# A change to a kernel

A Trainium2 kernel in raw Bass. Each change is traced through the code before it is run; then its result is given, and at the end why.

## The inputs

From the reference program:

~~~python
kernel_name = 'mk_perceiver_d2_seqx_r8_276f8c'
~~~

The reference program's inputs, by name, type and shape:

~~~text
x: float32 [8, 64, 512]
ctx_4096: float32 [8, 1601, 512]
L0_xattn_Wq: float32 [512, 4096]
L0_xattn_bq: float32 [4096]
L0_xattn_Wkv: float32 [512, 2048]
L0_xattn_bkv: float32 [2048]
L0_xattn_Wo: float32 [4096, 512]
L0_xattn_bo: float32 [512]
L0_attn_W_in: float32 [2048, 512]
L0_attn_conv_w: float32 [1024, 4]
L0_attn_conv_b: float32 [1024]
L0_attn_W_x: float32 [64, 1024]
L0_attn_W_dt: float32 [1024, 32]
L0_attn_b_dt: float32 [1024]
L0_attn_A_log: float32 [1024, 16]
L0_attn_D: float32 [1024]
L0_attn_W_out: float32 [512, 1024]
L0_ffn_weight: float32 [512, 512]
L0_ffn_bias: float32 [512]
L1_attn_wq: float32 [512, 512]
L1_attn_wk: float32 [512, 512]
L1_attn_wv: float32 [512, 512]
L1_attn_wo: float32 [512, 512]
L1_ffn_w_gate: float32 [8, 170, 64]
L1_ffn_w_up: float32 [8, 170, 64]
L1_ffn_w_down: float32 [8, 64, 170]
~~~

## The kernel

This version passes the check below. Parts that the changes do not touch are left out, as marked.

~~~python
from contextlib import ExitStack
import numpy as np
import concourse.bass as bass
from concourse import mybir
from concourse.alu_op_type import AluOpType as ALU
F32 = mybir.dt.float32
F32R = mybir.dt.float32r
ACT = mybir.ActivationFunctionType
AX_X = mybir.AxisListType.X
AX_XY = mybir.AxisListType.XY
P = 128
class Scope:
# ... lines 13 to 22 left out
    def sb(self, name, shape, dt=F32):
        return self.stack.enter_context(self.nc.sbuf_tensor(f"{self.name}_{name}", shape, dt))
# ... lines 25 to 31 left out
def apart(eng, passed):
    eng.sem_inc(passed, 1)
# ... lines 34 to 44 left out
        _, _, KC, self.S = ctx_t.shape
# ... lines 46 to 95 left out
class OutputInputs:
    def __init__(self, scope, context, early, o_dram, wo):
        B, _, _, GL = o_dram.shape
        G, H = wo.shape[2:]
# ... lines 100 to 109 left out
def cross_attention(nc, context, early, following, wk, wv, bk, bv, ident, ones, q_dram, o_dram):
    B, _, KC, S = context.ctx_t.shape
    NKV = wk.shape[0]
    D = wk.shape[3]
    NQ = q_dram.shape[3]
    NU = NQ // P
    SE, TILES = context.SE, context.TILES
    NC = -(-S // P)
    NG = -(-NC // 2)
    NT = len(TILES)
    SCALE = float(D) ** -0.5
    PIECES = [(0, 2), (2, 4), (4, 6), (6, NG)]
    NP = len(PIECES)
    NSLOT = 3
    def rows(c):
        return min(P, S - c * P)
    KV_TILES = NKV * NT + NKV // 2 * NG
    def key_at(j):
        return j // 2 * (2 * NT + NG) + j % 2 * NT
    def value_at(j):
        return key_at(j - j % 2) + 2 * NT
    def unit(b, j):
# ... lines 132 to 138 stand in the diff
            group(B - 1, j, True)
        tail(B - 1)
    def has_keys(j, last):
        return not (last and j == NKV - 1)
    with Scope(nc, "xa") as sc:
        ctx_hi, ctx_lo = context.hi, context.lo
        wk_raw, wk_hi, wk_lo = early.wk_raw, early.wk_hi, early.wk_lo
        wv_raw, wv_hi, wv_lo = early.wv_raw, early.wv_hi, early.wv_lo
        q_raw = sc.sb("q_raw", [P, 2, NQ])
        q_hi, q_lo = sc.sb("q_hi", [P, 2, NQ], F32R), sc.sb("q_lo", [P, 2, NQ], F32R)
        k_hi, k_lo = sc.sb("k_hi", [P, SE], F32R), sc.sb("k_lo", [P, SE], F32R)
# ... lines 150 to 156 stand in the diff
        o_sb = sc.sb("o_sb", [P, 2, NQ])
        bk_sb, bv_sb = sc.sb("bk_sb", [P, NKV]), sc.sb("bv_sb", [P, NKV])
        kv_ps = sc.ps("kv_ps", [P, 2, 512])
        s_ps = sc.ps("s_ps", [P, NSLOT, 512])
        m_ps = sc.ps("m_ps", [P, 2, NQ])
        o_ps = sc.ps("o_ps", [P, 2, 512])
        bias_in = sc.sem("bias_in")
        ctx_in, ctx_hi_set, ctx_lo_set = context.loaded, context.hi_set, context.lo_set
        wk_in, wv_in = early.wk_in, early.wv_in
        q_in = [sc.sem(f"q_in{i}") for i in range(2)]
# ... lines 167 to 170 left out
        s_full, s_free = sc.sem("s_full"), sc.sem("s_free")
        mx_step, mx_set, mt_full, nmx_set, diag_set, bm_full = (
            sc.sem(n) for n in ("mx_step", "mx_set", "mt_full", "nmx_set", "diag_set", "bm_full"))
        sub_set, exp_set, hi_set, sum_part, sum_set, lo_set, lo_dve = (
            sc.sem(n) for n in ("sub_set", "exp_set", "hi_set", "sum_part", "sum_set", "lo_set", "lo_dve"))
        o_full, sum_full, rden_set, on_set, o_free = (
            sc.sem(n) for n in ("o_full", "sum_full", "rden_set", "on_set", "o_free"))
        o_out = [sc.sem(f"o_out{i}") for i in range(2)]
        block = sc.block()
        def scored(j, p):
            a, z = PIECES[p]
            if z < NG:
                return st[:, j % 2, a:z, :, :]
            return st[0:rows(NC - 1), j % 2, a:z, :, 0:1]
        def by_chunk(t, p):
            a, z = PIECES[p]
            if z < NG:
                return t[:, 2 * a:2 * z, :].rearrange("p (g c) q -> p g c q", c=2)
            return t[0:rows(NC - 1), NC - 1:NC, :].unsqueeze(2)
        def d_ps(j, alone=False):
            if alone:
                return m_ps[:, 0, :]
            return o_ps[:, j % 2, NQ:2 * NQ]
        def free_before(b, j, g):
            if g < NSLOT:
                return unit(b, j) * NG + (NSLOT, 1, 2)[g]
            return unit(b, j) * NG + g + 1
        @block.sync
        def _(sp):
            def weights(b, j):
                sp.wait_ge(wk_split, unit(b, j) - 1)
                sp.dma_start(wk_raw[:, j % 2], wk[j % NKV]).then_inc(wk_in[j % 2], 16)
                sp.wait_ge(q_split, unit(b, j) - 1)
# ... lines 204 to 207 left out
            def store(b, j):
                sp.wait_ge(o_free, unit(b, j) + 1)
                apart(sp, passed_sp)
                sp.dma_start(o_dram[b, j], o_sb[:, j % 2]).then_inc(o_out[j % 2], 16)
            def group(b, j, last):
                if not last or j + 2 < NKV:
                    weights(b, j + 2)
                if j == 2 and not last:
# ... lines 216 to 219 left out
                if j == NKV - 2 and not last:
# ... lines 221 to 223 left out
                if j == NKV - 2 and last:
# ... lines 225 to 228 left out
            def first():
# ... lines 230 to 240 left out
        def _(pool):
# ... lines 242 to 248 left out
            def key_weights(b, j):
# ... lines 250 to 253 left out
                pool.wait_ge(s_full, unit(b, j - 1) * NG)
                halves(q_hi[:, j % 2], q_lo[:, j % 2], q_raw[:, j % 2], count(b, j, 1)).then_inc(q_split, 1)
            def value_weights(b, j):
                pool.wait_ge(wv_in, (b * (NKV // 2) + j // 2 + 1) * 16)
                pool.wait_ge(kv_full, b * KV_TILES + value_at(j - 2) + NG)
                halves(wv_hi[:, :, :], wv_lo[:, :, :], wv_raw[:, :, :], count(b, j, 2)).then_inc(wv_split, 1)
            def split_ctx(b, n):
                for t, (c, w) in enumerate(TILES):
                    pool.wait_ge(ctx_in[t], (n + 1) * 16)
                    used = min(NG, -(-(c + w) // (2 * P)))
# ... lines 264 to 269 left out
            def low(b, j, start=0):
                for p in range(start, NP):
                    pool.wait_ge(hi_set, unit(b, j) * NP + p + 1)
                    nc.gpsimd.tensor_tensor(by_chunk(pt_lo, p), scored(j, p).rearrange("p g q c -> p g c q"),
                                            by_chunk(pt_hi, p).bitcast(F32), ALU.subtract).then_inc(lo_set, 1)
            def first():
# ... lines 276 to 279 left out
                nc.gpsimd.memset(st[:, :, NG - 1, :, :], 0.0).then_inc(ready, 1)
                group(0, 0, False)
            def group(b, j, last):
                if not last or j + 2 < NKV:
                    key_weights(b, j + 2)
                low(b, j, 1 if last and j == NKV - 1 else 0)
                if j == NKV - 2 and not last:
                    split_ctx(b, b + 1)
                if j % 2 == 0 and (not last or j + 2 < NKV):
                    value_weights(b, j + 2)
            drive(pool, first, group, lambda b: None)
        @block.tensor
        def _(pe):
            def key_tile(b, j, t):
                c, w = TILES[t]
                n = key_at(j) + t
                if t == 0:
                    pe.wait_ge(wk_split, unit(b, j) + 1)
                if j % NKV == 0:
                    at = b + j // NKV
                    pe.wait_ge(ctx_lo_set, at * NT + t + 1)
                pe.wait_ge(kv_free, b * KV_TILES + n + 1)
                for kc in range(KC):
                    end = product(nc, kv_ps[:, n % 2, 0:w],
                                  (wk_hi[:, j % 2, kc], wk_lo[:, j % 2, kc]),
                                  (ctx_hi[:, kc, c:c + w], ctx_lo[:, kc, c:c + w]), kc == 0, kc == KC - 1)
                end.then_inc(kv_full, 1)
            def value_tile(b, j, g):
                n = value_at(j) + g
                if g == 0:
                    pe.wait_ge(wv_split, b * (NKV // 2) + j // 2 + 1)
                pe.wait_ge(kv_free, b * KV_TILES + n + 1)
                for c in range(2 * g, min(2 * g + 2, NC)):
                    for kc in range(KC):
                        s = slice(c * P, c * P + rows(c))
                        o = (c % 2) * 2 * D
                        end = product(nc, kv_ps[0:rows(c), n % 2, o:o + 2 * D],
                                      (ctx_hi[:, kc, s], ctx_lo[:, kc, s]),
                                      (wv_hi[:, kc, :], wv_lo[:, kc, :]), kc == 0, kc == KC - 1)
                end.then_inc(kv_full, 1)
            def scores(b, j):
                pe.wait_ge(q_split, unit(b, j) + 1)
                seen = -1
                for g in range(NG):
                    pe.wait_ge(s_free, free_before(b, j, g))
                    for c in range(2 * g, min(2 * g + 2, NC)):
                        r = rows(c)
                        t = (c * P + r - 1) // TILES[0][1]
                        if t > seen:
                            pe.wait_ge(kv_free, b * KV_TILES + key_at(j) + t + 3)
                            seen = t
                        s = slice(c * P, c * P + r)
                        o = (c % 2) * NQ
                        end = product(nc, s_ps[0:r, g % NSLOT, o:o + NQ], (k_hi[:, s], k_lo[:, s]),
                                      (q_hi[:, j % 2], q_lo[:, j % 2]), True, True)
                    end.then_inc(s_full, 1)
# ... lines 336 to 349 stand in the diff
                d = slice((j % 2) * D, (j % 2 + 1) * D)
                for p, (a, z) in enumerate(PIECES):
                    if between and p == NP - 1:
                        between()
                    if not alone:
                        pe.wait_ge(lo_set, unit(b, j) * NP + p + 1)
                    elif p == 0:
                        pe.wait_ge(lo_dve, 1)
                    else:
                        pe.wait_ge(lo_set, unit(b, j) * NP + p)
                    for c in range(2 * a, min(2 * z, NC)):
                        r = rows(c)
                        end = product(nc, o_ps[:, j % 2, 0:NQ], (v_hi[0:r, c, d], v_lo[0:r, c, d]),
                                      (pt_hi[0:r, c], pt_lo[0:r, c]), c == 0, c == NC - 1)
                    if alone and p == 1:
                        denominators(b, j, True).then_inc(sum_full, 1)
                if alone:
# ... lines 367 to 369 left out
            def first():
                for t in range(NT):
                    key_tile(0, 0, t)
                pe.wait_ge(ready, 1)
                group(0, 0, False, True)
            def group(b, j, last, alone=False):
                scores(b, j)
                keys = list(range(NT)) if has_keys(j, last) else []
                if j % 2:
                    attend(b, j - 1, lambda: turn_maxima(b, j))
                else:
                    for _ in range(3):
                        key_tile(b, j + 1, keys.pop(0))
                    turn_maxima(b, j)
                if keys:
                    key_tile(b, j + 1, keys.pop(0))
                spread_maxima(b, j)
                for t in keys:
                    key_tile(b, j + 1, t)
                if j % 2 == 0:
                    if not alone:
                        attend(b, j - 1)
                    for g in range(NG):
                        value_tile(b, j, g)
            drive(pe, first, group, lambda b: attend(b, NKV - 1, alone=True))
        @block.scalar
        def _(act):
            def key_tile(b, j, t):
                c, w = TILES[t]
                n = key_at(j) + t
                act.wait_ge(kv_full, b * KV_TILES + n + 1)
                nc.scalar.activation(k_hi[:, c:c + w], kv_ps[:, n % 2, 0:w], ACT.Identity,
                                     bias=bk_sb[:, j % NKV:j % NKV + 1]).then_inc(kv_hi, 1)
            def value_tile(b, j, g):
                n = value_at(j) + g
                act.wait_ge(kv_full, b * KV_TILES + n + 1)
                m = min(2, NC - 2 * g)
                r = rows(2 * g)
                nc.scalar.activation(v_hi[0:r, 2 * g:2 * g + m, :],
                                     kv_ps[0:r, n % 2, 0:m * 2 * D].rearrange("p (c d) -> p c d", c=m),
                                     ACT.Copy).then_inc(kv_hi, 1)
            def copies(b, j, start, until):
                for g in range(start, until):
                    m = min(2, NC - 2 * g)
                    r = rows(2 * g)
                    act.wait_ge(s_full, unit(b, j) * NG + g + 1)
                    nc.scalar.activation(st[0:r, j % 2, g, :, 0:m].rearrange("p q c -> p c q"),
                                         s_ps[0:r, g % NSLOT, 0:m * NQ].rearrange("p (c q) -> p c q", c=m),
                                         ACT.Copy).then_inc(s_free, 1)
            def diagonal(b, j):
                act.wait_ge(nmx_set, unit(b, j) + 1)
                for u in range(NU):
                    end = nc.scalar.activation(diag[:, u * P:(u + 1) * P], ident[:, :], ACT.Copy, scale=nmx[:, u:u + 1])
                end.then_inc(diag_set, 1)
            def exponential(b, j, p):
                t = scored(j, p)
                act.wait_ge(sub_set, unit(b, j) * NP + p + 1)
                nc.scalar.activation(t, t, ACT.Exp, scale=SCALE).then_inc(exp_set, 1)
            def high(b, j, p):
                act.wait_ge(exp_set, unit(b, j) * NP + p + 1)
                act.wait_ge(o_full, unit(b, j) + 1)
                nc.scalar.activation(by_chunk(pt_hi, p), scored(j, p).rearrange("p g q c -> p g c q"),
                                     ACT.Copy).then_inc(hi_set, 1)
            def with_bias(b, j):
                act.wait_ge(on_set, unit(b, j) + 3)
                nc.scalar.activation(o_sb[:, j % 2], o_sb[:, j % 2], ACT.Identity,
                                     bias=bv_sb[:, j:j + 1]).then_inc(o_free, 1)
            def first():
                act.wait_ge(bias_in, 32)
                for t in range(NT):
                    key_tile(0, 0, t)
                group(0, 0, False, True)
            def group(b, j, last, alone=False):
                if j % 2 == 0:
                    copies(b, j, 0, 3)
                    if not alone:
                        high(b, j - 1, 0)
                    copies(b, j, 3, NG)
                    if not alone:
                        high(b, j - 1, 1)
                    key_tile(b, j + 1, 0)
                    if not alone:
                        high(b, j - 1, 2)
                    key_tile(b, j + 1, 1)
                    if not alone:
                        high(b, j - 1, 3)
                    key_tile(b, j + 1, 2)
                    diagonal(b, j)
                    key_tile(b, j + 1, 3)
                    for p in range(NP):
# ... lines 460 to 462 left out
                    value_tile(b, j, 0)
                    if not alone:
# ... lines 465 to 467 left out
                    for g in range(1, NG):
                        value_tile(b, j, g)
                elif has_keys(j, last):
                    copies(b, j, 0, NG)
                    diagonal(b, j)
                    key_tile(b, j + 1, 0)
                    with_bias(b, j - 1)
                    exponential(b, j, 0)
                    key_tile(b, j + 1, 1)
                    exponential(b, j, 1)
                    key_tile(b, j + 1, 2)
                    exponential(b, j, 2)
                    exponential(b, j, 3)
                    key_tile(b, j + 1, 3)
                else:
                    copies(b, j, 0, NG)
                    diagonal(b, j)
# ... lines 485 to 491 stand in the diff
        def _(dve):
            def key_tile(b, j, t):
                c, w = TILES[t]
                n = key_at(j) + t
                dve.wait_ge(kv_hi, b * KV_TILES + n + 1)
                nc.vector.scalar_tensor_tensor(
                    out=k_lo[:, c:c + w], in0=kv_ps[:, n % 2, 0:w], scalar=bk_sb[:, j % NKV:j % NKV + 1],
                    in1=k_hi[:, c:c + w].bitcast(F32), op0=ALU.add, op1=ALU.subtract).then_inc(kv_free, 1)
            def value_tile(b, j, g):
                n = value_at(j) + g
                m = min(2, NC - 2 * g)
                r = rows(2 * g)
                dve.wait_ge(kv_hi, b * KV_TILES + n + 1)
                nc.vector.tensor_tensor(v_lo[0:r, 2 * g:2 * g + m, :],
                                        kv_ps[0:r, n % 2, 0:m * 2 * D].rearrange("p (c d) -> p c d", c=m),
                                        v_hi[0:r, 2 * g:2 * g + m, :].bitcast(F32),
                                        ALU.subtract).then_inc(kv_free, 1)
            def over_chunks(out, j, a, z, op):
# ... lines 510 to 524 stand in the diff
                                        negate=True).then_inc(nmx_set, 1)
            def shifted(b, j, p):
                t = scored(j, p)
                r, g, q, m = t.shape
                dve.wait_ge(bm_full, unit(b, j) + 1)
                nc.vector.tensor_tensor(t, t, m_ps[0:r, 1, :].unsqueeze(1).unsqueeze(3).broadcast_to([r, g, q, m]),
                                        ALU.add).then_inc(sub_set, 1)
# ... lines 532 to 541 stand in the diff
                                        by_chunk(pt_hi, p).bitcast(F32), ALU.subtract).then_inc(lo_dve, 1)
            def normalise(b, j, alone=False):
                n = unit(b, j)
                if alone:
                    dve.wait_ge(sum_full, 1)
                else:
                    dve.wait_ge(o_full, n + 2)
                nc.vector.reciprocal(rden[:, :], d_ps(j, alone)).then_inc(rden_set, 1)
                dve.wait_ge(rden_set, n + 1)
                if alone:
                    dve.wait_ge(o_full, n + 2)
                dve.wait_ge(o_out[j % 2], (b * (NKV // 2) + j // 2 + 1) * 16)
                nc.vector.tensor_tensor(o_sb[:, j % 2], o_ps[:, j % 2, 0:NQ], rden[:, :], ALU.mult).then_inc(on_set, 1)
            def first():
                dve.sem_inc(kv_free, 2)
                dve.sem_inc(s_free, NSLOT)
                dve.sem_inc(on_set, 2)
                dve.sem_inc(o_full, 1)
                dve.sem_inc(o_out[0], 16)
                dve.sem_inc(o_out[1], 16)
                dve.wait_ge(bias_in, 32)
                for t in range(NT):
                    key_tile(0, 0, t)
                dve.wait_ge(ready, 1)
                group(0, 0, False, True)
            def group(b, j, last, alone=False):
# ... lines 568 to 600 stand in the diff
                        shifted(b, j, p)
                    low(b, j, 0)
                    normalise(b, j - 1)
                    summed(b, j, 0)
                    summed(b, j, 1)
            drive(dve, first, group, lambda b: normalise(b, NKV - 1, alone=True))
class Chain:
    def __init__(self, eng, sem, start=0):
        self.eng, self.sem, self.count = eng, sem, start
    def __call__(self, ins):
        self.count += 1
        ins.then_inc(self.sem, 1)
        self.eng.wait_ge(self.sem, self.count)
def layernorm_transposed(nc, name, x_sb, xt_hi, xt_lo, ident, load=None, prepare=None, eps=1e-5):
    _, RT, H = x_sb.shape
    KC = H // P
    with Scope(nc, name) as sc:
        xn = sc.sb("xn", [P, RT, H])
# ... lines 619 to 624 left out
        first = sc.sb("first", [P, 1])
# ... lines 626 to 658 left out
        def _(act):
            act.wait_ge(eps_set, 1)
            nc.scalar.activation(first[:, :], eps_sb[:, :], ACT.Sqrt)
# ... lines 662 to 670 left out
        def _(pe):
            for r in range(RT):
                pe.wait_ge(xn_set, r + 1)
                for k in range(KC):
                    end = nc.tensor.transpose(t_ps[:, r, k * P:(k + 1) * P], xn[:, r, k * P:(k + 1) * P], ident[:, :])
# ... lines 676 to 680 left out
def queries(nc, x_sb, ident, xt_hi, xt_lo, wq, bq, q_dram, context, early):
# ... lines 682 to 684 left out
    B = q_dram.shape[0]
# ... lines 686 to 773 left out
def attention_output(nc, x_sb, early, o_dram, wo, bo):
    B, NKV, D, GL = o_dram.shape
    G, H = wo.shape[2:]
    L = GL // G
    RT = B * L // P
    with Scope(nc, "wo") as sc:
# ... lines 780 to 787 left out
        hi_set, lo_set, used, done, x_set = (sc.sem(n) for n in ("hi_set", "lo_set", "used", "done", "x_set"))
# ... lines 789 to 819 left out
        def _(dve):
# ... lines 821 to 831 left out
            for r in range(RT):
                nc.vector.tensor_tensor(x_sb[:, r, :], x_sb[:, r, :], bo_sb[:, :], ALU.add).then_inc(x_set, 1)
            for r in range(RT):
                dve.wait_ge(done, r + 1)
# ... lines 836 to 838 left out
        def _(pe):
            pe.sem_inc(used, 2)
            def pair(j0, first, last):
                for i in range(2):
                    for g in range(G):
                        pe.wait_ge(lo_set, (j0 + i + 2) * G + g + 1)
                        for r in range(RT):
# ... lines 846 to 850 left out
                            if end_of_all:
                                end.then_inc(done, 1)
# ... lines 853 to 991 left out
def mamba_parameters(nc, ssm_sb, u_sb, w_dt, b_dt, a_log, d_skip, ident, b_all, c_all, dt_sb, dtu, a_sb, dk, work, bc_dram,
# ... lines 993 to 997 left out
    with Scope(nc, "mr") as sc:
# ... lines 999 to 1008 left out
        d_ps = sc.ps("d_ps", [P, 4, 512])
# ... lines 1010 to 1042 left out
        def _(dve):
# ... lines 1044 to 1060 left out
            for c in range(DC):
                dve.wait_ge(d_abs, c + 1)
                nc.vector.tensor_scalar(work[:, c, :], d_ps[:, c % 4, :], bd[:, c:c + 1], 0.0,
                                        ALU.add, ALU.max).then_inc(d_read, 1)
            for c in range(DC):
                dve.wait_ge(d_read, c + 1)
                dve.wait_ge(ln_set, c + 1)
                nc.vector.tensor_tensor(dt_sb[:, c, :], dt_sb[:, c, :], work[:, c, :], ALU.add).then_inc(dt_set, 1)
# ... lines 1069 to 1071 left out
        def _(pe):
# ... lines 1073 to 1078 left out
            for c in range(DC):
# ... lines 1080 to 1083 left out
                nc.tensor.matmul(d_ps[:, c % 4, :], wd_lo[:, cs], n_both[0:RANK, :], start=False, stop=True).then_inc(d_full, 1)
        @block.scalar
        def _(act):
# ... lines 1087 to 1091 left out
            for c in range(DC):
                act.wait_ge(d_full, c + 1)
                nc.scalar.activation(dt_sb[:, c, :], d_ps[:, c % 4, :], ACT.Abs, bias=bd[:, c:c + 1]).then_inc(d_abs, 1)
# ... lines 1095 to 1102 left out
def mamba_scan(nc, u_sb, gate_sb, b_all, c_all, b_in, c_in, dt_sb, dtu, a_sb, dk, d_bu, h_c, w_out, wo_raw, ident):
    DC, R = dt_sb.shape[1:]
    NS = b_all.shape[1]
    DB, HN, B, L = d_bu.shape[1:]
# ... lines 1107 to 1118 left out
    with Scope(nc, "ms") as sc:
# ... lines 1120 to 1189 left out
        def _(dve):
            def output(c):
                dve.wait_ge(y_full, NH * (c + 1))
                nc.vector.scalar_tensor_tensor(out=u_sb[:, c, :], in0=u_sb[:, c, :], scalar=dk[:, c:c + 1],
                                               in1=y_ps[:, c % 2, :], op0=ALU.mult, op1=ALU.add).then_inc(y_out, 1)
            for i in range(STEPS + 1):
                if i < STEPS:
# ... lines 1197 to 1201 left out
                    nc.vector.tensor_tensor_scan(flat(h_c, i % HC) if pooled(i) else h_ps[i % DA][:, :],
                                                 h_ps[i % DA][:, :], flat(d_bu, i % DB), 0.0,
                                                 ALU.mult, ALU.add).then_inc(h_set, 1)
# ... lines 1205 to 1234 left out
def mamba_output(nc, x_sb, y_sb, raw, following):
    DC, R = y_sb.shape[1:]
    H = raw.shape[2]
    RT = R // P
    with Scope(nc, "mo") as sc:
# ... lines 1240 to 1242 left out
        hi_set, lo_set, done = (sc.sem(n) for n in ("hi_set", "lo_set", "done"))
# ... lines 1244 to 1254 left out
        def _(dve):
# ... lines 1256 to 1261 left out
            for r in range(RT):
                dve.wait_ge(done, r + 1)
                nc.vector.tensor_tensor(x_sb[:, r, :], ps[:, r, :], x_sb[:, r, :], ALU.add)
        @block.tensor
        def _(pe):
            for c in range(DC):
                pe.wait_ge(lo_set, c + 1)
                for r in range(RT):
# ... lines 1270 to 1272 left out
                    if c == DC - 1:
                        end.then_inc(done, 1)
def mamba(nc, x_sb, ident, B, w_in, conv_w, conv_b, w_x, w_dt, b_dt, a_log, d_skip, w_out,
          following):
    RT = x_sb.shape[1]
    H = x_sb.shape[2]
# ... lines 1279 to 1303 left out
class TernaryWeights:
    def __init__(self, nc, scope, w, bias):
        self.nc, self.w, self.bias = nc, w, bias
        KC, H = w.shape[1:]
# ... lines 1308 to 1316 left out
    def make(self, dve):
# ... lines 1318 to 1327 left out
        nc.vector.tensor_reduce(part[:, 1:2], neg[:, :, :].rearrange("p k n -> p (k n)"), AX_X,
                                ALU.add).then_inc(self.part_set, 1)
    def totals(self, pe, bank, ones):
        pe.wait_ge(self.part_set, 1)
        self.nc.tensor.matmul(bank[:, 0:2], ones[:, :], self.part[:, :], start=True, stop=True).then_inc(self.tot_full, 1)
# ... lines 1333 to 1341 left out
def ternary_linear(nc, x_sb, xt_hi, xt_lo, weights, ones):
    KC, H = weights.w.shape[1:]
    R = xt_hi.shape[2]
    RT = R // P
    with Scope(nc, "tl") as sc:
# ... lines 1347 to 1349 left out
        bias_in, own, done = (sc.sem(n) for n in ("bias_in", "own", "done"))
# ... lines 1351 to 1356 left out
        def _(dve):
# ... lines 1358 to 1362 left out
            for r in range(RT):
                dve.wait_ge(done, r + 1)
# ... lines 1365 to 1367 left out
        def _(pe):
            weights.totals(pe, tot_ps, ones)
            for r in range(RT):
# ... lines 1371 to 1375 left out
                end.then_inc(done, 1)
def context_attention(nc, x_sb, xt_hi, xt_lo, ctx, ident, c_dram):
    B, S, H = ctx.shape
# ... lines 1379 to 1382 left out
    NC = -(-S // P)
# ... lines 1384 to 1386 left out
    GROUPS = [(c, min(c + 2, NC)) for c in range(0, NC, 2)]
    if S % P and GROUPS[-1][1] - GROUPS[-1][0] > 1:
        GROUPS[-1:] = [(NC - 2, NC - 1), (NC - 1, NC)]
    NG = len(GROUPS)
    LO_DVE = 3
    EARLY = -(-(TILES[1][0] + TILES[1][1]) // P)
    def rows(c):
        return min(P, S - c * P)
# ... lines 1395 to 1415 left out
    with Scope(nc, "ca") as sc:
# ... lines 1417 to 1429 left out
        nat_in = [[sc.sem(f"nat_in{i}_{g}") for g in range(NG)] for i in range(2)]
# ... lines 1431 to 1434 left out
        s_full, s_free, nmax_set, exp_set, pt_full, pt_hi_set, pt_free = (
            sc.sem(n) for n in ("s_full", "s_free", "nmax_set", "exp_set", "pt_full", "pt_hi_set", "pt_free"))
        pv_done, rden_set, prob_set, c_set, pad_set, own = (
            sc.sem(n) for n in ("pv_done", "rden_set", "prob_set", "c_set", "pad_set", "own"))
        x_in = [sc.sem(f"x_in{r}") for r in range(R // P)]
        block = sc.block()
        def loaded(eng, h, i, g):
            eng.wait_ge(nat_in[i % 2][g], (h + i // 2 + 1) * 16)
        def split_done(eng, h, i, g):
            if g < LO_DVE:
                eng.wait_ge(lo_dve, (2 * h + i) * LO_DVE + g + 1)
            else:
                eng.wait_ge(lo_pool, (2 * h + i) * (NG - LO_DVE) + g - LO_DVE + 1)
        @block.sync
        def _(sp):
# ... lines 1450 to 1458 left out
            with sp.Fori(0, (B - 2) // 2) as h:
                for i in range(2):
                    for g, (a, z) in enumerate(GROUPS):
                        sp.wait_ge(t_full, (2 * h + i) * NC + z)
# ... lines 1463 to 1466 left out
        def _(pool):
            def step(h, i, has1, has2):
# ... lines 1469 to 1471 left out
                for g, (a, z) in enumerate(GROUPS):
                    r = rows(a)
                    loaded(pool, h, i, g)
                    pool.wait_ge(pv_done, (2 * h + i) * NG + g + 1)
# ... lines 1476 to 1478 left out
                for g, (a, z) in enumerate(GROUPS):
                    if g >= LO_DVE:
                        r = rows(a)
                        pool.wait_ge(n_hi_set, (2 * h + i) * NG + g + 1)
# ... lines 1483 to 1486 left out
        def _(pe):
            pe.sem_inc(pv_done, NG)
            def transpose(h, i, c):
                r = rows(c)
                n = (2 * h + i) * NC + c
                loaded(pe, h, i, group_of(c))
                pe.wait_ge(t_free, n + 1 + NS - ago(c))
                for k in range(KC):
                    end = nc.tensor.transpose(t_ps[:, slot(c), k * P:k * P + r],
                                              nat[0:r, i % 2, c, k * P:(k + 1) * P], ident[0:r, 0:r])
                end.then_inc(t_full, 1)
            def score_part(h, i, t, part):
                n = 2 * h + i
                c, w = TILES[t]
                if part == 0:
                    if t == 0:
                        pe.wait_ge(q_set, n * 2 + 2)
                    pe.wait_ge(t_free, n * NC + min(NC, -(-(c + w) // P)) + NS)
                    pe.wait_ge(s_free, n * NT + t + 1)
# ... lines 1506 to 1574 left out
        def _(act):
            def high(h, i, c):
                r = rows(c)
                act.wait_ge(t_full, (2 * h + i) * NC + c + 1)
# ... lines 1579 to 1583 left out
            def step(h, i, has1, has2):
# ... lines 1585 to 1588 left out
                if has1:
# ... lines 1590 to 1593 left out
                    nc.scalar.activation(prob[:, 0:S], prob[:, 0:S], ACT.Exp, bias=nmax[:, 0:1],
                                         accum_out=den[:, :]).then_inc(exp_set, 1)
# ... lines 1596 to 1603 left out
                if i >= 0:
                    if not has1:
                        act.wait_ge(c_out, B * 16)
                        act.wait_ge(pv_done, B * NG)
# ... lines 1608 to 1622 left out
        def _(dve):
            parts = list(pt_parts())
            step_x = Chain(dve, own)
            def low(h, i, c):
                r = rows(c)
                dve.wait_ge(t_hi_set, (2 * h + i) * NC + c + 1)
                nc.vector.tensor_tensor(t_lo[:, :, c * P:c * P + r], transposed(c, r),
                                        t_hi[:, :, c * P:c * P + r].bitcast(F32), ALU.subtract).then_inc(t_free, 1)
            def natural_low(h, i, g):
                a, z = GROUPS[g]
                r = rows(a)
                dve.wait_ge(n_hi_set, (2 * h + i) * NG + g + 1)
                nc.vector.tensor_tensor(n_lo[0:r, a:z, :], nat[0:r, i % 2, a:z, :],
                                        n_hi[0:r, a:z, :].bitcast(F32), ALU.subtract).then_inc(lo_dve, 1)
            def maximum(h, i, t):
# ... lines 1638 to 1640 left out
                nc.vector.tensor_scalar(prob[:, c:c + w], s_ps[:, t % 2, 0:w], 1.0, None, ALU.mult, ALU.max,
                                        accum_out=tmax[:, t:t + 1]).then_inc(s_free, 1)
            def normalise(n):
                dve.wait_ge(exp_set, n + 1)
                nc.vector.reciprocal(rden[:, :], den[:, :]).then_inc(rden_set, 1)
                dve.wait_ge(rden_set, n + 1)
                nc.vector.tensor_scalar(prob[:, 0:S], prob[:, 0:S], rden[:, 0:1], None, ALU.mult).then_inc(prob_set, 1)
            def step(h, i, has1, has2):
# ... lines 1649 to 1651 left out
                if has1:
# ... lines 1653 to 1660 left out
                    dve.wait_ge(s_free, n * NT + NT + 2)
# ... lines 1662 to 1680 left out
                if i >= 0:
                    b = 2 * h + i
                    dve.wait_ge(pv_done, b * NG + 2 * NG)
                    dve.wait_ge(c_out, b * 16 + 16)
                    nc.vector.tensor_copy(c_sb[:, :], c_ps[:, :]).then_inc(c_set, 1)
                if has1:
                    for at, (g, a, z, r, last) in enumerate(parts):
                        dve.wait_ge(pt_hi_set, n * len(parts) + at + (1 if last else 2))
# ... lines 1689 to 1693 left out
            dve.sem_inc(s_free, 2)
# ... lines 1695 to 1704 left out
class OctonionWeights:
# ... lines 1706 to 1741 left out
    def zero(self, eng):
        eng.memset(self.rest[:, :, :, :], 0.0).then_inc(self.zero_set, 1)
# ... lines 1744 to 1763 left out
    def totals(self, pe, bank, ones):
        pe.wait_ge(self.part_set, 4)
        self.nc.tensor.matmul(bank[:, 0:4], ones[:, :], self.part[:, :], start=True, stop=True).then_inc(self.tot_full, 1)
# ... lines 1767 to 1809 left out
    def spread_down(self, eng, waits, out):
        waits.wait_ge(self.down_tern, 1)
        for c in range(8):
            self.permuted(eng, out[:, c], self.down[:, :, :], self.sign_down[:, c, :], c).then_inc(self.down_set, 1)
        waits.wait_ge(self.down_tern, 2)
        for c in range(8, self.FC):
            self.permuted(eng, out[:, c], self.rest[:, c - 8], self.sign_rest[:, c - 8, :], 0).then_inc(self.down_set, 1)
def self_attention(nc, x_sb, xt_hi, xt_lo, w_qkv, w_o, rotary, head_mask, causal, ident, ones, B, NH, weights):
    RT, H = x_sb.shape[1:]
# ... lines 1819 to 1826 left out
    with Scope(nc, "sa") as top:
# ... lines 1828 to 1832 left out
        with Scope(nc, "sa1") as sc:
# ... lines 1834 to 1879 left out
            def _(pe):
# ... lines 1881 to 1901 left out
                for b in range(B):
# ... lines 1903 to 1905 left out
                    for k in range(KC):
                        rows = [xd[:, b % 2, i, k].rearrange("p h l -> p (h l)") for i in range(2)]
# ... lines 1908 to 1945 left out
            def _(dve):
# ... lines 1947 to 1956 left out
                for n in range(len(units)):
# ... lines 1958 to 1963 left out
                    nc.vector.scalar_tensor_tensor(out=out[:, 0], in0=src[:, 1], scalar=rot[:, 2:3], in1=a[:, 0],
                                                   op0=ALU.mult, op1=ALU.add).then_inc(r_set, 1)
                    nc.vector.scalar_tensor_tensor(out=out[:, 1], in0=src[:, 0], scalar=rot[:, 1:2], in1=a[:, 1],
                                                   op0=ALU.mult, op1=ALU.add).then_inc(r_set, 1)
# ... lines 1968 to 1979 left out
        with Scope(nc, "sa2") as sc:
# ... lines 1981 to 1999 left out
            def blocks(eng, out, kt, n, sem):
# ... lines 2001 to 2094 left out
            def _(dve):
# ... lines 2096 to 2106 left out
                def sums(n):
# ... lines 2108 to 2132 left out
        with Scope(nc, "sa3") as sc:
# ... lines 2134 to 2137 left out
            t_full, hi_set, lo_set, done = (sc.sem(n) for n in ("t_full", "hi_set", "lo_set", "done"))
# ... lines 2139 to 2144 left out
            def _(pe):
# ... lines 2146 to 2152 left out
                for r in range(RT):
# ... lines 2154 to 2160 left out
                    end.then_inc(done, 1)
# ... lines 2162 to 2168 left out
            def _(dve):
# ... lines 2170 to 2178 left out
                for r in range(RT):
                    dve.wait_ge(done, r + 1)
                    nc.vector.tensor_tensor(x_sb[:, r, :], ps[:, r, :], x_sb[:, r, :], ALU.add)
def octonion_ffn(nc, x_sb, xt_hi, xt_lo, weights):
    RT, H = x_sb.shape[1:]
    KC, FC, width, scale = weights.KC, weights.FC, weights.width, weights.scale
    R = RT * P
    with Scope(nc, "fo") as sc:
# ... lines 2187 to 2192 left out
        gu_full, g_set, u_read, h_hi_set, h_lo_set, used, done = (
            sc.sem(n) for n in ("gu_full", "g_set", "u_read", "h_hi_set", "h_lo_set", "used", "done"))
# ... lines 2195 to 2199 left out
        def _(pe):
            def down(c):
# ... lines 2202 to 2204 left out
                for r in range(RT):
# ... lines 2206 to 2209 left out
                    if c == FC - 1:
                        end.then_inc(done, 1)
# ... lines 2212 to 2247 left out
        def _(dve):
# ... lines 2249 to 2266 left out
            for r in range(RT):
                dve.wait_ge(done, r + 1)
# ... lines 2269 to 2288 left out
def perceiver(nc, x, ctx, ctx_t, identity, xa, ma, fl, sa, of, out):
    B = ctx.shape[0]
    _, RT, H = x.shape
# ... lines 2292 to 2294 left out
    q_dram = nc.dram_tensor("q_scratch", (B, NKV, P, GL), F32, kind="Internal").ap()
    o_dram = nc.dram_tensor("o_scratch", (B, NKV, P, GL), F32, kind="Internal").ap()
    c_dram = nc.dram_tensor("c_scratch", (B, 2 * R // B, H), F32, kind="Internal").ap()
    with Scope(nc, "all") as sc:
        x_sb, ident, ones = sc.sb("x", [P, RT, H]), sc.sb("ident", [P, P]), sc.sb("ones", [P, P])
        x_in, x_out = sc.sem("x_in"), sc.sem("x_out")
        with nc.Block() as block:
# ... lines 2302 to 2305 left out
            def _(sp):
                sp.dma_start(x_sb[:, :, :], x).then_inc(x_in, 16)
                sp.dma_start(ident[:, :], identity).then_inc(x_in, 16)
# ... lines 2309 to 2338 left out
def kernel(**inputs):
# ... lines 2340 to 2344 left out
    def rows(w, shape=None):
        w = np.asarray(w)
        return lay(w.reshape(-1, P, *w.shape[1:]).swapaxes(0, 1))
    i = {k: np.asarray(v) for k, v in inputs.items()}
    B, L, H = i["x"].shape
    S = i["ctx_4096"].shape[1]
# ... lines 2351 to 2407 left out
    alone = {
# ... lines 2409 to 2424 left out
~~~

## The check

Each version is built for the chip and then run in the instruction-level simulator with its race detector on. The run must end, and the outputs must be finite and agree with the reference within bounds. A version can fail by a data race, a semaphore race, a deadlock, NaN or inf, wrong values, a read of memory that it has not written, or a refusal by the build. The simulator fills memory that was never written with NaN and refuses most reads of bytes that still belong to an earlier tile.

## Change 1, to the kernel above

~~~diff
--- before.py
+++ after.py
@@ -132,7 +132,7 @@
         return b * NKV + j
     def drive(eng, first, group, tail):
         first()
-        with eng.Fori(0, B - 1) as b:
+        for b in range(B - 1):
             for j in range(1, NKV + 1):
                 group(b, j, False)
         for j in range(1, NKV):
@@ -150,7 +150,7 @@
         v_hi, v_lo = sc.sb("v_hi", [P, NC, 2 * D], F32R), sc.sb("v_lo", [P, NC, 2 * D], F32R)
         st = sc.sb("st", [P, 2, NG, NQ, 2])
         pt_hi, pt_lo = sc.sb("pt_hi", [P, NC, NQ], F32R), sc.sb("pt_lo", [P, NC, NQ], F32R)
-        mx, sums = sc.sb("mx", [P, 2, NQ]), sc.sb("sums", [P, 3, NQ])
+        mx, sums = sc.sb("mx", [P, 2, NQ]), sc.sb("sums", [P, 2, NQ])
         nmx = sc.sb("nmx", [P, NU])
         diag, ones_r = sc.sb("diag", [P, NQ], F32R), sc.sb("ones_r", [P, P], F32R)
         rden = sc.sb("rden", [P, NQ])
@@ -336,14 +336,14 @@
             def turn_maxima(b, j):
                 pe.wait_ge(mx_set, unit(b, j) + 1)
                 for u in range(NU):
-                    end = nc.tensor.transpose(m_ps[:, 0, u * P:(u + 1) * P], mx[:, 0, u * P:(u + 1) * P], ident[:, :])
+                    end = nc.tensor.transpose(m_ps[:, 0, u * P:(u + 1) * P], mx[:, 1, u * P:(u + 1) * P], ident[:, :])
                 end.then_inc(mt_full, 1)
             def spread_maxima(b, j):
                 pe.wait_ge(diag_set, unit(b, j) + 1)
                 nc.tensor.matmul(m_ps[:, 1, :], ones_r[:, :], diag[:, :], start=True, stop=True).then_inc(bm_full, 1)
             def denominators(b, j, alone=False):
                 pe.wait_ge(sum_set, unit(b, j) + 1)
-                return nc.tensor.matmul(d_ps(j, alone), ones[:, :], sums[:, 2, :], start=True, stop=True)
+                return nc.tensor.matmul(d_ps(j, alone), ones[:, :], sums[:, 1, :], start=True, stop=True)
             def attend(b, j, between=None, alone=False):
                 pe.wait_ge(on_set, unit(b, j) + 1)
                 pe.wait_ge(kv_free, b * KV_TILES + value_at(j) + NG + 2)
@@ -485,7 +485,7 @@
                     for p in range(NP):
                         exponential(b, j, p)
                         high(b, j, p)
-                        if p == 0:
+                        if p == NP - 2:
                             with_bias(b, j - 1)
             drive(act, first, group, lambda b: with_bias(b, NKV - 1))
         @block.vector
@@ -510,15 +510,18 @@
                 return nc.vector.tensor_reduce(out, st[:, j % 2, a:z, :, :].rearrange("p g q c -> p q g c"), AX_XY, op)
             def maxima(b, j):
                 n = unit(b, j)
-                for h in range(2):
-                    dve.wait_ge(s_free, n * NG + 3 * (h + 1) + NSLOT)
-                    over_chunks(mx[:, h, :], j, 3 * h, 3 * h + 3, ALU.max).then_inc(mx_step, 1)
-                dve.wait_ge(mx_step, n * 3 + 2)
-                nc.vector.tensor_tensor(mx[:, 0, :], mx[:, 0, :], mx[:, 1, :], ALU.max).then_inc(mx_step, 1)
-                r = rows(NC - 1)
+                first, r = m_ps[:, 1, :], rows(NC - 1)
+                dve.wait_ge(s_free, n * NG + 3 + NSLOT)
+                if n > 0:
+                    dve.wait_ge(sub_set, n * NP)
+                over_chunks(first, j, 0, 3, ALU.max).then_inc(mx_step, 1)
+                dve.wait_ge(s_free, n * NG + 6 + NSLOT)
+                over_chunks(mx[:, 0, :], j, 3, 6, ALU.max).then_inc(mx_step, 1)
+                dve.wait_ge(s_free, n * NG + NG + NSLOT)
+                dve.wait_ge(mx_step, n * 3 + 1)
+                nc.vector.tensor_tensor(first[0:r], first[0:r], st[0:r, j % 2, NG - 1, :, 0], ALU.max).then_inc(mx_step, 1)
                 dve.wait_ge(mx_step, n * 3 + 3)
-                dve.wait_ge(s_free, n * NG + NG + NSLOT)
-                nc.vector.tensor_tensor(mx[0:r, 0, :], mx[0:r, 0, :], st[0:r, j % 2, NG - 1, :, 0], ALU.max).then_inc(mx_set, 1)
+                nc.vector.tensor_tensor(mx[:, 1, :], mx[:, 0, :], first, ALU.max).then_inc(mx_set, 1)
             def negated(b, j):
                 dve.wait_ge(mt_full, unit(b, j) + 1)
                 nc.vector.tensor_reduce(nmx[:, :], m_ps[:, 0, :].rearrange("p (u k) -> p u k", u=NU), AX_X, ALU.max,
@@ -532,10 +535,14 @@
             def summed(b, j, h):
                 n = unit(b, j)
                 dve.wait_ge(exp_set, n * NP + 2 * h + 2)
-                over_chunks(sums[:, h, :], j, PIECES[2 * h][0], PIECES[2 * h + 1][1], ALU.add).then_inc(sum_part, 1)
-                if h == 1:
+                if h == 0:
+                    if n > 1:
+                        dve.wait_ge(rden_set, n - 1)
+                    over_chunks(d_ps(j), j, PIECES[0][0], PIECES[1][1], ALU.add).then_inc(sum_part, 1)
+                else:
+                    over_chunks(sums[:, 0, :], j, PIECES[2][0], PIECES[3][1], ALU.add).then_inc(sum_part, 1)
                     dve.wait_ge(sum_part, n * 2 + 2)
-                    nc.vector.tensor_tensor(sums[:, 2, :], sums[:, 0, :], sums[:, 1, :], ALU.add).then_inc(sum_set, 1)
+                    nc.vector.tensor_tensor(sums[:, 1, :], sums[:, 0, :], d_ps(j), ALU.add).then_inc(sum_set, 1)
             def low(b, j, p):
                 dve.wait_ge(hi_set, unit(b, j) * NP + p + 1)
                 nc.vector.tensor_tensor(by_chunk(pt_lo, p), scored(j, p).rearrange("p g q c -> p g c q"),
@@ -568,33 +575,31 @@
                 maxima(b, j)
                 if j % 2 == 0:
                     key_tile(b, j + 1, 0)
+                    if not alone:
+                        summed(b, j - 1, 0)
                     key_tile(b, j + 1, 1)
                     negated(b, j)
                     key_tile(b, j + 1, 2)
+                    if not alone:
+                        summed(b, j - 1, 1)
                     shifted(b, j, 0)
                     key_tile(b, j + 1, 3)
                     for p in range(1, NP):
                         shifted(b, j, p)
-                    summed(b, j, 0)
                     if not alone:
                         normalise(b, j - 1)
                     value_tile(b, j, 0)
+                    summed(b, j, 0)
+                    value_tile(b, j, 1)
                     summed(b, j, 1)
-                    for g in range(1, NG):
+                    for g in range(2, NG):
                         value_tile(b, j, g)
                 elif has_keys(j, last):
                     negated(b, j)
                     normalise(b, j - 1)
-                    shifted(b, j, 0)
-                    key_tile(b, j + 1, 0)
-                    shifted(b, j, 1)
-                    key_tile(b, j + 1, 1)
-                    shifted(b, j, 2)
-                    key_tile(b, j + 1, 2)
-                    shifted(b, j, 3)
-                    key_tile(b, j + 1, 3)
-                    summed(b, j, 0)
-                    summed(b, j, 1)
+                    for p in range(NP):
+                        shifted(b, j, p)
+                        key_tile(b, j + 1, p)
                 else:
                     negated(b, j)
                     for p in range(NP):
~~~

### Trace

1. The hunks, in order.
- `drive`: `Fori(0, B - 1)` becomes a Python `range`, so `b` is a plain integer.
- `sums` shrinks from 3 to 2 rows.
- PE: `turn_maxima` reads `mx[:, 1]`; `denominators` reads `sums[:, 1]`.
- ACT, last group: `with_bias` moves from p = 0 to p = NP-2.
- `maxima`: the first partial goes to `m_ps[:, 1, :]`, with a new wait on `sub_set`.
- `summed`: the h = 0 partial goes to `d_ps(j)` = `o_ps[:, j % 2, NQ:2*NQ]`, guarded by `rden_set`.
- DVE `group`: the `summed` of an odd unit moves into the next even group; the value tiles are reordered.

2. Sizes. `s_ps[..., 512]` holds two chunks of NQ, and `m_ps` is [P, 2, NQ]. The pieces end at NG and `maxima` covers 0-3, 3-6 and NG-1, so NG = 7. ACT issues key tiles 0..3, so NT = 4. With NQ = 256, `m_ps` is one 2 KiB bank, and each `o_ps[:, i]` is one bank, holding the output in columns 0:256 and `d_ps` in 256:512.

3. `drive`. With integer `b`, `if n > 0` and `if n > 1` are decided in Python. Groups are issued for the same (b, j) pairs, so semaphore totals keep their values. SBUF use shrinks by one `sums` row.

4. `maxima`. Does the write of `m_ps[:, 1]` meet an older reader or writer? At n = 0 there is none. At n = 1 it waits `sub_set >= 4`, so all four `shifted` of unit 0 are complete, and each of those had waited `bm_full`. PE's next access to that bank is `turn_maxima`, behind `mx_set`. Steps per unit are 3: reduce, reduce, partial-row max. The row max waits n*3+1 and the last op waits n*3+3, so both read completed data. `first` is fully written by the first reduce. Each tensor_tensor has only one PSUM input and its output is fp32. This hunk is closed by `dve.wait_ge(mx_step, n * 3 + 3)` and `mx_set`.

5. `mx[:, 1]` WAR: PE reads it for unit n, then signals `mt_full`, which `negated(n)` awaits before DVE reaches `maxima(n+1)`. Closed.

6. Who still reads `st` when an odd unit's sum is late? For odd u, `summed(u, 1)` runs in group u+1 before `shifted(u+1, 0)`. ACT overwrites that half of `st` in `copies(u+2)`, after `exponential(u+1, ...)`, which waits on `sub_set` of unit u+1. DVE is a strict FIFO queue, so those sums precede the overwrite.

7. `sums[:, 1]` WAR against `denominators(n-1)`: `normalise(n-1)` waits `o_full` before `summed(n, 1)` in every branch. The omitted tail of `attend` (367-369) holds the normal denominator call; the later reciprocal of `d_ps` relies on it. That call waits for `sum_set`, so the exact `d_ps` bytes are ordered.

8. Does `with_bias` late in the last group block? It needs `normalise(NKV-2)`. DVE reaches that after four `shifted` and `low(b, j, 0)`, whose `hi_set` comes from `high(b, j, 0)`, issued earlier on ACT. No cycle. In even groups, `summed(j-1, *)` needs exponentials issued by ACT before `copies(j)`; no cycle there either.

9. Bank sharing in `o_ps`, even unit j. DVE issues value tile 0, `summed(j, 0)`, value tile 1, `summed(j, 1)`, then value tiles 2..6. PE's `attend(j)` waits `kv_free >= ... value_at(j) + NG + 2`, which needs all seven value tiles. Both sums lie ahead of the last tile in FIFO, so bank 0 is quiet on DVE before the matmuls start.

10. Same question, odd unit u, handled in even group j = u+1. DVE order: `maxima(j)`, key tile 0, `summed(u, 0)` (writes bank 1), key tile 1, `negated(j)`, key tile 2, `summed(u, 1)` (ends by reading `d_ps(u)` in bank 1). PE order: three key tiles, `turn_maxima(j)`, key tile 3, `spread_maxima(j)`, `attend(u)`. The h = 0 write is safe: `spread_maxima` waits `diag_set`, from `nmx_set`, from `negated(j)`, later in the DVE queue. Does anything cover the h = 1 read?
- Key tile 3 on PE has n = key_at(j)+7 and waits `kv_free` at key_at(j)+8. With the initial 2, six tiles suffice: four of j and tiles 0, 1 of j+1. DVE key tile 2 is not required.
- `diag_set` follows `negated(j)`, before the h = 1 sum.
- `on_set >= unit+1`, started at 2, needs only `normalise(u-2)`.
- `kv_free` for `value_at(u)` was met in the previous group.
- `lo_set` comes from Pool after `hi_set`; `high(u, p)` waits on `exp_set` and `o_full` of the preceding attend. None depends on `sum_set(u)`.
So PE may write `o_ps[:, 1, 0:NQ]`, partitions 0-127, while DVE reads `o_ps[:, 1, NQ:2*NQ]`.

11. Is the window real? After `negated`, DVE runs a 512-column key tile, then a reduce over 3*256*2 = 1536 elements (about 1.6 us at 0.96 GHz), then the read. ACT needs two 128-column diagonals and PE key tile 3 and one 256-column matmul before `attend`, which issues products for every chunk. The read lands inside the chain. The Trainium skill's PSUM page says two engines on one bank and quadrant collide even on disjoint columns, and that guarding goes by bank × quadrant.

12. The last unit, bank 1 again. DVE: `low(b, j, 0)` increments `lo_dve`, then `normalise(j-1)`, then `summed(j, 0)` writes `o_ps[:, 1, NQ:]`. PE's `attend(alone=True)` starts on `lo_dve >= 1` for p = 0; only `denominators` waits for `sum_set`. DVE's write, and later its read, can run beside PE's writes to bank 1. A second unguarded place.

13. Do the values suffer otherwise? `start=True` clears bits, not data, so `d_ps` keeps the partial sum; a pure value comparison would not reveal the fault. No deadlock or unwritten read appeared.

14. Weighing: the maxima rewrite, `st` reuse and semaphore counts close. What stays open is the new `d_ps` partial sharing a bank with the running `attend`, first at unit 1 and again in the tail. The forecast is a PSUM bank conflict between DVE and PE. The remaining doubt is whether the detector treats disjoint columns of one bank as a conflict.

Verdict before the run: it fails with a data race (chance of passing: 27 in 100).

### Result

The version failed with a data race.

~~~text
PsumBankConflict: PSUM bank conflict (core 0): DVE READ(xa_o_ps) and the earlier PE WRITE(xa_o_ps) both use PSUM bank 7, partitions 0-31, and nothing orders them: the earlier instruction is PE instruction #937 and engine DVE is only synchronized with PE instructions through #901.
Prior Instruction I-3440 :  PE Matmult out=[dt.float32@xa_o_ps_set+512:[[1024, 128], [1, 256]]] in=[dt.float32r@xa_pt_lo_set+1792:[[3328, 128], [1, 256]], dt.float32r@xa_v_hi_set+1920:[[3328, 128], [1, 128]]] start_tensor_calc=False stop_tensor_calc=False tile_size=(128, 128) tile_position=(0, 0) 
Current Instruction I-21663 : DVE TensorTensor wait:S[xa_sum_part]>=4 out=[dt.float32@xa_sums_set+256:[[512, 128], [1, 256]]] in=[dt.float32@xa_sums_set:[[512, 128], [1, 256]], dt.float32@xa_o_ps_set+768:[[1024, 128], [1, 256]]] op=AluOpType.add  update:S[xa_sum_set]++1
~~~

## Trying a fix

Step 10: `sum_part>=4` is unit 1's h = 1 sum, reading `xa_o_ps` +768 beside PE #937's `attend` write at +512, bank 7; DVE is synchronised only through #901. The sum must precede `negated`. Step 12's tail needs both sums before `low` signals `lo_dve`.

~~~diff
--- before.py
+++ after.py
@@ -579,8 +579,8 @@
                         summed(b, j - 1, 0)
                     key_tile(b, j + 1, 1)
+                    if not alone:
+                        summed(b, j - 1, 1)
                     negated(b, j)
                     key_tile(b, j + 1, 2)
-                    if not alone:
-                        summed(b, j - 1, 1)
                     shifted(b, j, 0)
                     key_tile(b, j + 1, 3)
@@ -605,8 +605,8 @@
                     for p in range(NP):
                         shifted(b, j, p)
-                    low(b, j, 0)
                     normalise(b, j - 1)
                     summed(b, j, 0)
                     summed(b, j, 1)
+                    low(b, j, 0)
             drive(dve, first, group, lambda b: normalise(b, NKV - 1, alone=True))
 class Chain:
~~~

`diag_set` now follows the odd unit's last read of the scratch partial in `d_ps`, and `lo_dve` follows both tail sums, so `attend` finds the bank quiet. Counts and space stay. The new risk is a cycle: ACT issues the odd exponentials before the next copies, and in the tail `with_bias` needs only `normalise(j - 1)`, which still precedes the sums. No cycle appears; left-out lines and a fault hidden so far remain the doubt. Chance of passing: 87 in 100.

The patched version passed the check.

The run confirms that the patched order leaves no conflict on either bank; it was not run on a chip. Moving the h = 1 sum ahead of `negated` and both tail sums ahead of `low` cures the fault. "The sum must precede `negated`" is too strong: a PE wait on `sum_set` before `attend` would order it too. The same wait would serve the tail, so its "needs both sums before `low`" is too strong as well. The patch gives up overlap: `negated` and the tail's `low` now wait behind sums. No run tested the tail hunk alone.

## Why change 1 failed

The rule is one engine at a time per bank and quadrant, disjoint columns included, and the Trainium skill's PSUM page states it. A wait that covers only the first write of the scratch partial does not cover its last read.

Before the change both partials and their total lay in the SBUF tile `sums`, so DVE's sums touched no bank of `o_ps`, and `sum_set` before `denominators` was enough.

By that page a chip would be harmed: such overlaps raise PSUM_COLLISION and mostly corrupt the read (not run).

The trace in hindsight. The forecast was right. Step 10 decided it, and the message settles step 14's doubt about disjoint columns.

Step 13 is false for a chip: "a pure value comparison would not reveal the fault". The PSUM page says colliding readers mostly get wrong data.

Step 11's "512-column key tile" is a guess, since `TILES` is not printed. Step 7 rests partly on the left-out tail of `attend`. Step 12's second fault follows from the code, but no run reported it.

To carry over. When a scratch partial moves into spare columns of a PSUM bank, check every write and read of it against every access another engine makes to that bank in the same quadrants, and find the wait that covers the last read, not just the first write.
